# A change to a kernel

A Trainium2 kernel in raw Bass. Each change is traced through the code before it is run; then its result is given, and at the end why.

## The inputs

The reference program's inputs, by name, type and shape:

~~~text
x: float32 [4, 512, 256]
ctx_1024: float32 [4, 512, 256]
g_xattn: float32 [1]
g_ffn: float32 [1]
L0_xattn_Wq: float32 [256, 256]
L0_xattn_bq: float32 [256]
L0_xattn_Wk: float32 [256, 256]
L0_xattn_bk: float32 [256]
L0_xattn_Wv: float32 [256, 256]
L0_xattn_bv: float32 [256]
L0_xattn_Wf: float32 [16, 64]
L0_xattn_bf: float32 [64]
L0_xattn_Wo: float32 [256, 256]
L0_xattn_bo: float32 [256]
L0_ffn_index_b: int32 [512]
L0_ffn_index_t: int32 [512]
L0_ffn_sw1: float32 [128, 256]
L0_ffn_sb1: float32 [128]
L0_ffn_sw2: float32 [128, 256]
L0_ffn_sb2: float32 [128]
L0_ffn_sw3: float32 [256, 128]
L0_ffn_sb3: float32 [256]
L0_ffn_s_ln_g: float32 [128]
L0_ffn_s_ln_b: float32 [128]
L0_ffn_sg_w: float32 [1, 256]
L0_ffn_sg_b: float32 [1]
L0_ffn_eg_w: float32 [8, 256]
L0_ffn_eg_b: float32 [8]
L0_ffn_exp_bias: float32 [8]
L0_ffn_ew1: float32 [8, 128, 256]
L0_ffn_eb1: float32 [8, 128]
L0_ffn_ew2: float32 [8, 128, 256]
L0_ffn_eb2: float32 [8, 128]
L0_ffn_ew3: float32 [8, 256, 128]
L0_ffn_eb3: float32 [8, 256]
L0_ffn_sel_ln_g: float32 [128]
L0_ffn_sel_ln_b: float32 [128]
~~~

## The kernel

This version passes the check below. Parts that the changes do not touch are left out, as marked.

~~~python
from contextlib import ExitStack
import concourse.bass as bass
from concourse import mybir
P = 128
F32 = mybir.dt.float32
F32R = mybir.dt.float32r
BF16 = mybir.dt.bfloat16
I32 = mybir.dt.int32
U32 = mybir.dt.uint32
ALU = mybir.AluOpType
ACT = mybir.ActivationFunctionType
AX_X = mybir.AxisListType.X
# ... lines 13 to 19 stand in the diff
    KD = D // P
    HD, FD = 16, w_f_diag.shape[1] // 8
    PAIRS = D // (2 * HD)
    PG = PAIRS // KD
    H = sw3.shape[0]
    E = w_gate.shape[1] - 1
    EP = E // 2
    MT = index.shape[2]
    M = MT * P
    EC = ew.shape[1]
    ECB = EC // NB
    assert 2 * FD == P and H == P and PG == 4 and T == 4 and MT == 4 and KD == 2 and ECB * NB == EC
    R_BV, R_BF, R_BO, R_GX = 0, D, D + FD, 2 * D + FD
    R_SB, R_GB, R_XB = 0, 2 * H + D, 2 * H + D + E + 1
# ... lines 34 to 40 left out
    with ExitStack() as ctx:
        def sb(name, shape, dt=F32):
            return ctx.enter_context(nc.sbuf_tensor(name, shape, dt))
        def sb_split(name, shape):
            return sb(name + "_hi", shape, F32R), sb(name + "_lo", shape, F32R)
        def sem(name):
            return ctx.enter_context(nc.semaphore(name))
        wq2, wk2, wv2, wo2 = (sb_split(n, [P, KD, D]) for n in ("wq", "wk", "wv", "wo"))
        wf_sb = sb("wf_sb", [P, 8 * FD])
        sw12_2 = sb_split("sw12s", [P, KD, 2 * H])
        sw3_2 = sb_split("sw3s", [P, D])
        ew2 = sb_split("ews", [P, EC, 512])
        rows_sb = sb("rows_sb", [P, rows_a.shape[1]])
        rows2_sb = sb("rows2_sb", [P, rows_b.shape[1]])
        cols_sb = sb("cols_sb", [P, cols.shape[1]])
        pm_sb = sb("pm_sb", [P, part_mask.shape[1]])
        wg_sb = sb("wg_sb", [P, KD, E + 1])
        ident_sb = sb("ident_sb", [P, P])
        ident_bf = sb("ident_bf", [P, P], BF16)
        ones_sb = sb("ones_sb", [P, 2 * HD])
        ones3 = sb("ones3", [P, P], BF16)
        bias3 = sb("bias3", [P, 2 * H + D], BF16)
# ... lines 63 to 69 stand in the diff
        xs = sb("xs", [P, NB * T, D])
        x1 = xs
        ctx_sb = sb("ctx_sb", [P, KD, S])
        ctx2 = sb_split("ctx", [P, KD, S])
        kT2 = sb_split("kT", [P, KD, S])
        vv = sb("vv", [P, T, D])
        x_cur = sb("x_cur", [P, T, D])
        nm_cur = sb("nm_cur", [P, T])
        rs_cur = sb("rs_cur", [P, T])
        xn = sb("xn", [P, T, D])
        xnT2 = sb_split("xnT", [P, KD, S])
        kTf = sb("kTf", [P, KD, S])
        qTf = sb("qTf", [P, KD, S])
        full = sb("full", [P, KD, S])
        kf = sb("kf", [P, T, PAIRS * P])
        kf_sum = sb("kf_sum", [P, PAIRS * P])
        kf_flat = kf[:].rearrange("p t n -> p (t n)")
# ... lines 87 to 93 stand in the diff
        st1 = sb("st1", [P, NB * T, 6])
        mv1 = sb("mv1", [P, NB * T, 2])
        ve = sb("ve", [P, 2 * NB * T])
        nm = sb("nm", [P, 2 * NB * T])
        st2 = sb("st2", [P, T, 6])
        mv2 = sb("mv2", [P, T, 2])
        stage = qf[:]
        sg, hu, hz, zn = (kf[:, 0, 512 * 0:512 * 1], kf[:, 0, 512:1024], kf[:, 1, 0:512], kf[:, 1, 512:1024])
        sg, hu, hz, zn = (a.rearrange("p (t h) -> p t h", t=T) for a in (sg, hu, hz, zn))
        sh, yo = (kf[:, n, :].rearrange("p (t d) -> p t d", t=T) for n in (2, 3))
        z_full = (kf_sum[:, 0:S], kf_sum[:, S:2 * S])
        zT2 = tuple(tuple(a[:, n, :] for a in aT2) for n in range(2))
        st3 = sb("st3", [P, T, 6])
        mv3 = sb("mv3", [P, T, 2])
# ... lines 108 to 110 left out
        xg, shg = (qf[:, 2 * n:2 * n + 2, :].rearrange("p a n -> p (a n)").rearrange("p (t d) -> p t d", t=MT)
                   for n in range(2))
        ebs = qf[:, 4:8, :]
        xgn, base, fin = xs[:, 0:4, :], xs[:, 4:8, :], xs[:, 8:12, :]
        acc_h, acc_y = xs[:, 12:16, :], ctx_sb[:].rearrange("p k (n d) -> p (k n) d", d=D)
        part_h = (x_cur[:], at[:].rearrange("p k (n d) -> p (k n) d", d=D))
# ... lines 117 to 150 left out
        bank = [ctx.enter_context(nc.psum_tensor(f"bank{i}", [P, 512], F32)) for i in range(8)]
# ... lines 152 to 157 left out
        in_wk, in_ctx_a, in_ctx_b, in_ctx, in_pm, in_wv, in_x0, in_x, in_cols, in_rows, in_id, in_wq, in_wf, in_wo, in_ffn, in_moe, in_wg, in_idx, in_ew = (
            sem(n) for n in ("in_wk", "in_ctx_a", "in_ctx_b", "in_ctx", "in_pm", "in_wv", "in_x0", "in_x", "in_cols", "in_rows", "in_id", "in_wq",
                             "in_wf", "in_wo", "in_ffn", "in_moe", "in_wg", "in_idx", "in_ew"))
        x1_stored, sh_stored, out_stored, xg_in, shg_in, scattered = (
            sem(n) for n in ("x1_stored", "sh_stored", "out_stored", "xg_in", "shg_in", "scattered"))
        consts_ready, tanh_ready, tbo_ready, bf_consts, parts = (
            sem(n) for n in ("consts_ready", "tanh_ready", "tbo_ready", "bf_consts", "parts"))
        st1_ready, mv1_ready, ve_ready = (sem(n) for n in ("st1_ready", "mv1_ready", "ve_ready"))
        x_cur_in, cur_ready, held, pool_held, act_held = (
            sem(n) for n in ("x_cur_in", "cur_ready", "held", "pool_held", "act_held"))
        (w_hi, w_lo, ctx0_hi, ctx_hi, ctx_ready, ew_hi, ew_lo, kT_ready, xnT_hi, xnT_ready, qT_ready,
         aT_hi, aT_ready) = (
            sem(n) for n in ("w_hi", "w_lo", "ctx0_hi", "ctx_hi", "ctx_ready", "ew_hi", "ew_lo", "kT_ready",
                             "xnT_hi", "xnT_ready", "qT_ready", "aT_hi", "aT_ready"))
        pe_k, pe_v, pe_xt, pe_q, pe_kf, pe_qf, pe_kv, pe_kvt, pe_den, pe_num, pe_wo = (
            sem(n) for n in ("pe_k", "pe_v", "pe_xt", "pe_q", "pe_kf", "pe_qf", "pe_kv", "pe_kvt", "pe_den", "pe_num", "pe_wo"))
        (xn_ready, xb_ready, v_ready, kf_added, kf_ready, qf_ready, kvs_ready, kvd_zero, kvd_ready,
         den_ready, rden_ready, at_ready, x1_ready) = (
            sem(n) for n in ("xn_ready", "xb_ready", "v_ready", "kf_added", "kf_ready",
                             "qf_ready", "kvs_ready", "kvd_zero", "kvd_ready", "den_ready", "rden_ready", "at_ready",
                             "x1_ready"))
        st2_ready, mv2_ready = (sem(n) for n in ("st2_ready", "mv2_ready"))
        pe_h, pe_zt, pe_y, rows_lo_ready = (sem(n) for n in ("pe_h", "pe_zt", "pe_y", "rows_lo_ready"))
        last_xn_ready = sem("last_xn_ready")
        (sg_ready, hu_ready, hz_ready, st3_ready, mv3_ready, ve3_ready, rs3_ready,
         zn_ready, z_hi, zT_ready, sh_ready, yo_ready) = (
            sem(n) for n in ("sg_ready", "hu_ready", "hz_ready", "st3_ready",
                             "mv3_ready", "ve3_ready", "rs3_ready", "zn_ready", "z_hi", "zT_ready", "sh_ready",
                             "yo_ready"))
        idx_step, idx_ready, dve_g, rsg_ready, xgn_ready, pe_xgt, xgT_hi, xgT_ready, pe_gate, gate_added, sc_ready = (
            sem(n) for n in ("idx_step", "idx_ready", "dve_g", "rsg_ready", "xgn_ready", "pe_xgt", "xgT_hi", "xgT_ready",
                             "pe_gate", "gate_added", "sc_ready"))
        rank_ready, route_step, dif_ready, swt_ready, oh_ready, oh3_ready, pe_oht, ohT_ready, pe_eb, ebs_ready = (
# ... lines 191 to 196 stand in the diff
        (pe_hm, h_part, hs_ready, sgm_ready, dve_m, ve_m_ready, rsm_ready, znm_ready, pe_ztm, zm_hi, zTm_ready,
# ... lines 198 to 203 stand in the diff
        def row2(a, n):
            return rows2_sb[:, a:a + n]
        def col(a):
            return cols_sb[:, a:a + 1]
        def bc(a, n):
            return a.unsqueeze(1).to_broadcast([P, n, a.shape[1]])
        def bcl(a, n):
            return a.unsqueeze(2).to_broadcast([P, a.shape[1], n])
        def staged(n, like):
            a = stage[:, n, :]
            return a.rearrange("p (k n) -> p k n", k=like.shape[1]) if len(like.shape) == 3 else a[:, 0:like.shape[1]]
        SPLITS = [(staged(n, w[0]), w, s_, v) for n, (w, s_, v) in enumerate(
            ((wk2, in_wk, 16), (wv2, in_wv, 16), (wq2, in_wq, 16), (wo2, in_wo, 16),
# ... lines 217 to 219 left out
        def _(sp):
            ctx_v = by_k(ctx_t)
            xv = by_tile(x)
            sp.dma_start(SPLITS[0][0], by_k(w_k)).then_inc(in_wk, 16)
            for k in range(KD):
                sp.dma_start(ctx_sb[:, k, :], ctx_v[:, k, 0:S]).then_inc((in_ctx_a, in_ctx_b)[k], 16)
            sp.dma_start(xs[:, 0:T, :], xv[:, 0:T, :]).then_inc(in_x0, 16)
            for n in range(1, 3):
                sp.dma_start(SPLITS[n][0], by_k((w_v, w_q)[n - 1])).then_inc(SPLITS[n][2], 16)
            sp.dma_start(wf_sb[:], w_f_diag).then_inc(in_wf, 16)
            sp.dma_start(rows_sb[:], rows_a.partition_broadcast(P)).then_inc(in_rows, 16)
            sp.dma_start(rows2_sb[:], rows_b.partition_broadcast(P)).then_inc(in_moe, 16)
            sp.dma_start(SPLITS[3][0], by_k(w_o)).then_inc(in_wo, 16)
            sp.dma_start(SPLITS[4][0], by_k(sw12)).then_inc(in_ffn, 16)
            sp.dma_start(SPLITS[5][0], sw3).then_inc(in_ffn, 16)
            for n in range(3):
                sp.dma_start(eb_st[n * E:n * E + E, :], eb).then_inc(in_moe, 16)
# ... lines 237 to 242 stand in the diff
            def load_batch(b):
                sp.wait_ge(ctx_ready, b + 1)
                sp.dma_start(ctx_sb[:], ctx_v[:, :, bass.ds(b * S, S)]).then_inc(in_ctx, 16)
                sp.wait_ge(ew_lo, ECB * b)
                sp.dma_start(ew_st[:], ew[:, bass.ds(b * ECB, ECB), :]).then_inc(in_ew, 16)
            def store_x1(b):
                sp.wait_ge(x1_ready, 2 * b + 2)
                sp.dma_start(s1[:, bass.ds(b * T, T), :], x1[:, bass.ds(b * T, T), :]).then_inc(x1_stored, 16)
            sp.wait_ge(in_x, 16)
            load_cur(1)
            with sp.Fori(1, NB - 1) as b:
                load_batch(b)
                sp.wait_ge(xn_ready, 4 * b + 4)
# ... lines 256 to 258 left out
            sp.wait_ge(xn_ready, 4 * NB)
            load_cur(0)
            with sp.Fori(1, NB) as b:
                store_x1(b)
            with sp.Fori(0, NB) as b:
                sp.wait_ge(sh_ready, 2 * b + 4)
                sp.dma_start(s2[:, bass.ds(b * T, T), :], sh).then_inc(sh_stored, 16)
                sp.wait_ge(yo_ready, 2 * b + 4)
                sp.dma_start(o[:, bass.ds(b * T, T), :], yo).then_inc(out_stored, 16)
            sp.wait_ge(scattered, 16 * MT)
        @block.tensor
        def _(pe):
            def mm3(dst, lhs, rhs, start, stop):
                pe.matmul(dst, lhs[0], rhs[0], start=start, stop=False)
                pe.matmul(dst, lhs[1], rhs[0], start=False, stop=False)
                return pe.matmul(dst, lhs[0], rhs[1], start=False, stop=stop)
            def cut(pair, *at):
                return tuple(a[at] for a in pair)
            ALL = slice(None)
            def tok(t):
                return slice(t * P, (t + 1) * P)
            def transposes(src, dst, k, done):
                for t in range(T):
                    last = pe.transpose(dst[:, t * P:(t + 1) * P], src[:, t, k * P:(k + 1) * P], ident_sb[:])
# ... lines 283 to 292 left out
            def out_proj(b, dsts):
                pe.wait_ge(aT_ready, 2 * b + 2)
                for n, dst in enumerate(dsts):
                    for t in (2 * n, 2 * n + 1):
                        for k in range(KD):
                            last = mm3(halves(dst)[:, t % 2, :], cut(aT2, ALL, k, tok(t)), cut(wo2, ALL, k),
                                       k == 0, k == KD - 1)
                    last.then_inc(pe_wo, 1)
            def strip(g):
                return slice(32 * g, 32 * g + 32)
            def key_features(b, c):
                for t in range(T):
                    for g in range(PG):
                        last = pe.matmul(quarters(bank[2 + g])[:, t, :], kTf[strip(g), c, tok(t)],
                                         wf_sb[strip(g), tok(g)], start=True, stop=True)
                        if t == T - 1:
                            last.then_inc(pe_kf, 1)
            def query_features(b, c):
                for g in range(PG):
                    pe.matmul(bank[2 + g][:], wf_sb[strip(g), tok(g)], qTf[strip(g), c, :], start=True, stop=True)\
                        .then_inc(pe_qf, 1)
            def attention(b, first):
                if first:
# ... lines 316 to 321 stand in the diff
                    for m in range(KD):
                        last = mm3(bank[6 + m][:], cut(wk2, ALL, k, tok(m)), cut(ctx2, ALL, k), k == 0, k == KD - 1)
                        if k == KD - 1:
                            last.then_inc(pe_k, 1)
                if first:
                    pe.wait_ge(w_lo, W_V)
                for n in range(2):
                    if not first:
                        pe.wait_ge(xnT_hi, 2 * b + 1 + n)
                    for t in (2 * n, 2 * n + 1):
                        for k in range(KD):
                            last = mm3(halves(bank[n])[:, t % 2, :], cut(ctx2, ALL, k, tok(t)), cut(wv2, ALL, k),
                                       k == 0, k == KD - 1)
                    last.then_inc(pe_v, 1)
                if first:
                    pe.wait_ge(in_id, 16)
                    rows_t(0, False, (bank[4], bank[5]))
                if first:
                    pe.wait_ge(w_lo, W_Q)
                pe.wait_ge(xnT_ready, 2 * b + 2)
                for m in range(KD):
                    pe.wait_ge(kT_ready, 2 * b + 1 + m)
                    for k in range(KD):
                        last = mm3(bank[6 + m][:], cut(wq2, ALL, k, tok(m)), cut(xnT2, ALL, k), k == 0, k == KD - 1)
                    last.then_inc(pe_q, 1)
                if first:
# ... lines 348 to 360 left out
                if first:
                    pe.wait_ge(consts_ready, 2)
                for c in range(KD):
                    for t in range(T):
                        for g in range(PG):
                            p = PG * c + g
                            pe.matmul(quarters(bank[6])[32 * g:32 * g + 32, c, :], vv[:, t, 32 * p:32 * p + 32],
                                      kf_pair[:, p, t, :], start=(t == 0), stop=(t == T - 1))
                for c in range(KD):
                    for t in range(T):
                        for g in range(PG):
                            last = pe.matmul(quarters(bank[6])[32 * g:32 * g + 32, KD + c, :], ones_sb[:],
                                             kf_pair[:, PG * c + g, t, :], start=(t == 0), stop=(t == T - 1))
                last.then_inc(pe_kv, 1)
                pe.wait_ge(qf_ready, 8 * b + 4)
                query_features(b, 1)
                pe.wait_ge(kvs_ready, b + 1)
                for n in range(2 * KD):
                    last = pe.transpose(quarters(bank[6])[:, n, :], kvs[:, n, :], ident_sb[:])
                last.then_inc(pe_kvt, 1)
# ... lines 381 to 395 stand in the diff
                attention(b, False)
            def bias(dst, at_):
                pe.matmul(dst, ones3[:], bias3[:, at_:at_ + 256], start=True, stop=False)
            def ffn_up(b, n):
                for t in (2 * n, 2 * n + 1):
                    dst = halves(bank[6 + n])[:, t % 2, :]
                    bias(dst, R_SB)
                    for k in range(KD):
                        last = mm3(dst, cut(ffn_rows2[b], ALL, k, tok(t)), cut(sw12_2, ALL, k), False, k == KD - 1)
                last.then_inc(pe_h, 1)
            def up_again(b):
                if b < NB - 1:
                    pe.wait_ge(xnT_ready, 2 * NB + 2 * b + 2)
                else:
# ... lines 410 to 416 left out
                pe.wait_ge(zn_ready, 4 * b + 4)
                for t in range(T):
                    last = pe.transpose(bank[4][:, t * P:(t + 1) * P], zn[:, t, :], ident_sb[:])
                last.then_inc(pe_zt, 1)
            def ffn_down(b, pairs=(0, 1)):
                pe.wait_ge(zT_ready, b + 1)
                pe.wait_ge(x1_ready, 2 * NB)
                for n in pairs:
                    pe.wait_ge(sh_ready, 2 * b + 1 + n)
                    pe.wait_ge(yo_ready, 2 * b + 1 + n)
                    for t in (2 * n, 2 * n + 1):
                        dst = halves(bank[2 + n])[:, t % 2, :]
                        bias(dst, R_SB + 2 * H)
# ... lines 430 to 436 stand in the diff
            ffn_up(0, 1)
            rows_t(NB + 1, True)
            rows_t(NB + 2, True)
            out_proj(NB - 1, (bank[2], bank[3]))
            up_again(1)
            z_t(0)
            up_again(2)
            ffn_down(0)
            rows_t(NB + 3, True, last_batch=True)
            z_t(1)
            up_again(3)
            ffn_down(1, (0,))
            z_t(2)
            ffn_down(1, (1,))
            ffn_down(2)
# ... lines 452 to 463 left out
            def expert_up(t, j):
# ... lines 465 to 468 left out
                for k in range(KD):
                    last = mm3(bank[j][:], cut(xgT2, ALL, k, tok(t)), cut(ew2, ALL, k * EP + j), k == 0, k == KD - 1)
# ... lines 471 to 529 left out
        def _(act):
            act.sem_inc(sh_ready, 2)
            act.sem_inc(sh_stored, 16)
            def weight_hi(n):
                st, w, s_, v = SPLITS[n]
                act.wait_ge(s_, v)
                act.activation(w[0][:], st, ACT.Copy).then_inc(w_hi, 1)
            def split_evac(dst, m, src, hi_sem, b=None):
                kw = {} if b is None else {"bias": b}
                f = ACT.Copy if b is None else ACT.Identity
                act.activation(dst[0][:, m, :], src[:], f, **kw)
                act.activation(full[:, m, :], src[:], f, **kw).then_inc(hi_sem, 1)
            weight_hi(0)
            for k in range(KD):
                act.wait_ge((in_ctx_a, in_ctx_b)[k], 16)
                act.activation(ctx2[0][:, k, :], ctx_sb[:, k, :], ACT.Copy).then_inc(ctx0_hi, 1)
            for n in range(1, 3):
                weight_hi(n)
            def rows_evac(n, low_taken, total, src=(bank[0], bank[1]), dst=xnT2):
                for k in range(KD):
# ... lines 550 to 552 left out
                    split_evac(dst, k, src[k], xnT_hi)
            def keys_evac(b, first):
                for m in range(KD):
                    act.wait_ge(pe_k, 2 * b + 1 + m)
                    act.activation(kTf[:, m, :], bank[6 + m][:], ACT.Identity, bias=col(C_BK + m)).then_inc(kT_ready, 1)
            def output_hi(b, v_total, between=None):
                act.wait_ge(pe_v, v_total)
                act.sem_inc(act_held, 1)
                for c in range(KD):
# ... lines 562 to 564 left out
                    act.activation(aT2[0][:, c, :], at[:, c, :], ACT.Copy).then_inc(aT_hi, 1)
            def expert_hi(b):
                act.wait_ge(in_ew, 16 * b + 16)
                act.sem_inc(act_held, 1)
                for n in range(ECB):
                    act.activation(ew2[0][:, b * ECB + n, :], ew_st[:, n, :], ACT.Copy).then_inc(ew_hi, 1)
            def attention(b, first):
                if first:
                    act.wait_ge(in_rows, 16)
                    act.activation(tanh_g[:], row(R_GX, 2), ACT.Tanh).then_inc(tanh_ready, 1)
                    act.wait_ge(tanh_ready, 1)
                    act.wait_ge(in_cols, 16)
                    keys_evac(b, first)
# ... lines 578 to 581 left out
                else:
                    keys_evac(b, first)
                    output_hi(b - 1, 2 * b + 2)
                for m in range(KD):
                    act.wait_ge(pe_q, 2 * b + 1 + m)
                    act.activation(qTf[:, m, :], bank[6 + m][:], ACT.Identity, bias=col(C_BQ + m)).then_inc(qT_ready, 1)
                for j in range(2 * T):
                    act.wait_ge(kf_added, 8 * b + j + 1)
                    part = kf_flat[:, j * 512:j * 512 + 512]
                    act.activation(part, part, ACT.Relu).then_inc(kf_ready, 1)
                for p in range(PAIRS):
                    if p == 2:
                        expert_hi(b)
                    if p == 4:
                        act.wait_ge(pe_kv, b + 1)
                        act.activation(kvs[:], quarters(bank[6]), ACT.Copy).then_inc(kvs_ready, 1)
                    act.wait_ge(pe_qf, 8 * b + p + 1)
                    if first and p == 0:
# ... lines 600 to 610 stand in the diff
            def rows_hi(n):
                for k in range(KD):
                    act.wait_ge(pe_xt, 2 * n + 1 + k)
                    act.activation(ffn_rows2[n - NB][0][:, k, :], bank[k][:], ACT.Copy).then_inc(xnT_hi, 1)
            def gate_sigmoid(b, n, first=False):
                act.wait_ge(pe_h, 2 * b + 1 + n)
                if not first:
                    act.wait_ge(hz_ready, 2 * b)
                act.activation(sg[:, 2 * n:2 * n + 2, :], halves(bank[6 + n])[:, :, 0:H], ACT.Sigmoid).then_inc(sg_ready, 1)
            def z_evac(b):
                act.wait_ge(pe_zt, b + 1)
                act.activation(z_full[b % 2], bank[4][:], ACT.Identity, bias=col(C_SB), scale=col(C_SG))
                act.activation(zT2[b % 2][0], bank[4][:], ACT.Identity, bias=col(C_SB), scale=col(C_SG)).then_inc(z_hi, 1)
            def shared_evac(b, pairs=(0, 1)):
                for n in pairs:
                    act.wait_ge(pe_y, 2 * b + 1 + n)
                    act.wait_ge(sh_stored, 16 * b + 16)
                    act.activation(sh[:, 2 * n:2 * n + 2, :], halves(bank[2 + n]), ACT.Copy).then_inc(sh_ready, 1)
            def first_gates():
                gate_sigmoid(0, 0, True)
                gate_sigmoid(0, 1, True)
                rows_evac(NB + 1, xnT_ready, 2 * NB + 1, dst=kT2)
# ... lines 633 to 648 left out
            for k in range(KD):
                act.wait_ge(pe_xgt, k + 1)
                act.activation(full[:, k, :], bank[k][:], ACT.Copy).then_inc(xg_full, 1)
            for k in range(KD):
                act.activation(xgT2[0][:, k, :], bank[k][:], ACT.Copy).then_inc(xgT_hi, 1)
# ... lines 654 to 657 left out
            act.activation(ohT[:], bank[7][:].bitcast(BF16)[0:3 * E, 0:MT * P].rearrange("p (t q) -> p t q", t=MT),
                           ACT.Copy).then_inc(ohT_ready, 1)
# ... lines 660 to 663 left out
            def pick(t, banks, made, dst, free, done):
                if t >= 2:
                    act.wait_ge(free, t - 1)
                for j in range(2):
                    act.wait_ge(made, EP * t + j + 1)
                    for par in range(2):
                        act.activation(dst[t % 2][:, 2 * j + par, :], halves(banks(j))[:, par, :], ACT.Copy,
# ... lines 671 to 675 left out
            def expert_bias(t):
                act.wait_ge(pe_eb, t + 1)
                act.activation(ebs[:, t, :], bank[7][:], ACT.Copy).then_inc(ebs_ready, 1)
# ... lines 679 to 681 left out
            def expert_z(t):
# ... lines 683 to 686 left out
                act.activation(zfm[:, t % 2, :], bank[4][:, 0:P], ACT.Identity, bias=col(C_EB), scale=col(C_EG))
                act.activation(zTm2[0][:, t % 2, :], bank[4][:, 0:P], ACT.Identity, bias=col(C_EB), scale=col(C_EG))\
# ... lines 689 to 705 left out
        def _(dve):
            def low(dst, whole, hi, done):
                return dve.tensor_tensor(dst, whole, hi.bitcast(F32), ALU.subtract).then_inc(done, 1)
            def stats(src, st, mv, n, st_sem, mv_sem, total, by_register):
                for t in range(n):
                    last = dve.bn_stats(st[:, t, :], src(t))
# ... lines 712 to 725 left out
            def x_stats(b):
                stats(lambda t: xs[:, T * b + t, :], st1[:, T * b:T * b + T, :], mv1[:, T * b:T * b + T, :], T,
                      st1_ready, mv1_ready, b + 1, False)
                dve.tensor_scalar(ve[:, T * b:T * b + T], mv1[:, T * b:T * b + T, 1], LN_EPS, None, ALU.add)\
                   .then_inc(ve_ready, 1)
                dve.tensor_scalar(nm[:, T * b:T * b + T], mv1[:, T * b:T * b + T, 0], -1.0, None, ALU.mult)\
                   .then_inc(ve_ready, 1)
            def bf16_parts(whole, dst, m1, m2, count):
                for n, m in enumerate((m1, m2)):
                    dve.tensor_copy(dst, whole).then_inc(parts, 1)
                    dve.wait_ge(parts, count + 2 * n + 1)
                    dve.scalar_tensor_tensor(whole, dst, m, whole, ALU.mult, ALU.add).then_inc(parts, 1)
                    dve.wait_ge(parts, count + 2 * n + 2)
                dve.tensor_copy(dst, whole).then_inc(parts, 1)
            dve.sem_inc(yo_ready, 2)
            dve.sem_inc(out_stored, 16)
# ... lines 742 to 748 stand in the diff
                ins.then_inc(sem_, 1)
                dve.wait_ge(sem_, step[0])
            weight_lo(0)
            for k in range(KD):
                dve.wait_ge(ctx0_hi, k + 1)
                low(ctx2[1][:, k, :], ctx_sb[:, k, :], ctx2[0][:, k, :], ctx_ready)
            dve.wait_ge(in_x0, 16)
            x_stats(0)
            for n in range(1, 3):
                weight_lo(n)
            dve.wait_ge(in_id, 16)
            dve.tensor_copy(ident_bf[:], ident_sb[:]).then_inc(bf_consts, 1)
            dve.wait_ge(in_pm, 16)
            dve.tensor_copy(ones3[:], pm_sb[:, 0:1].to_broadcast([P, P])).then_inc(bf_consts, 1)
            dve.wait_ge(in_moe, 64)
            bf16_parts(row2(R_SB, 2 * H + D), bias3[:], pm_sb[:, 1:2], pm_sb[:, 2:3], 0)
            for n in range(3, 6):
                weight_lo(n)
            bf16_parts(eb_st[:], eb3p[:], pm_sb[0:3 * E, 3:4], pm_sb[0:3 * E, 4:5], 5)
# ... lines 768 to 774 stand in the diff
                    low(aT2[1][:, c, :], at[:, c, :], aT2[0][:, c, :], aT_ready)
            def residual(b, srcs):
                for n, src in enumerate(srcs):
                    dve.wait_ge(xb_ready, b + 1)
                    dve.wait_ge(pe_wo, 2 * b + 1 + n)
                    rows = bass.ds(b * T + 2 * n, 2)
                    dve.scalar_tensor_tensor(x1[:, rows, :], halves(src), tanh_g[:, 0:1], xs[:, rows, :], ALU.mult, ALU.add)\
                       .then_inc(x1_ready, 1)
            def x1_stats(b):
                dve.wait_ge(x1_ready, 2 * b + 2)
                dve.sem_inc(held, 1)
                stats(lambda t: x1[:, b * T + t, :], st2, mv2, T, st2_ready, mv2_ready, b + 1, True)
                rows = bass.ds(b * T + NB * T, T)
                dve.tensor_scalar(ve[:, rows], mv2[:, :, 1], LN_EPS, None, ALU.add).then_inc(ve_ready, 1)
                dve.tensor_scalar(nm[:, rows], mv2[:, :, 0], -1.0, None, ALU.mult).then_inc(ve_ready, 1)
                dve.wait_ge(ve_ready, 2 * b + 2 * NB + 2)
            def index_rows():
                dve.wait_ge(in_idx, 16)
                for n, size in ((0, NB), (1, S)):
# ... lines 794 to 796 left out
                    link(idx_step, dve.tensor_tensor(v, v, neg, ALU.add))
# ... lines 798 to 800 left out
                link(idx_step, dve.scalar_tensor_tensor(idf[:, 6, :], idf[:, 0, :], float(S), idf[:, 1, :], ALU.mult, ALU.add))
                link(idx_step, dve.tensor_copy(gidx[:], idf[:, 6, :]))
                link(idx_step, dve.tensor_tensor(idf[:, 7, :], idf[:, 4, :], idf[:, 5, :], ALU.mult))
                link(idx_step, dve.tensor_scalar(idf[:, 7, :], idf[:, 7, :], -float(N), float(N), ALU.mult, ALU.add))
                link(idx_step, dve.tensor_tensor(idf[:, 6, :], idf[:, 6, :], idf[:, 7, :], ALU.add))
# ... lines 806 to 808 left out
            def attention(b, first):
                for n in range(2):
                    dve.wait_ge(pe_v, 2 * b + 1 + n)
                    dve.tensor_tensor(vv[:, 2 * n:2 * n + 2, :], halves(bank[n]), bc(row(R_BV, D), 2), ALU.add)\
                       .then_inc(v_ready, 1)
                if not first:
                    output_lo(b - 1)
                    residual(b - 1, (bank[0], bank[1]))
                for j in range(2 * T):
                    dve.wait_ge(pe_kf, 8 * b + j + 1)
                    dve.tensor_tensor(kf_flat[:, j * 512:j * 512 + 512].rearrange("p (h f) -> p h f", f=FD),
                                      bank[2 + j % 4][:].rearrange("p (h f) -> p h f", f=FD), bc(row(R_BF, FD), 8),
                                      ALU.add).then_inc(kf_added, 1)
                if first:
                    dve.wait_ge(in_x, 16)
                    for n in range(1, NB):
                        x_stats(n)
                else:
                    x1_stats(b - 1)
                for n in range(ECB):
# ... lines 829 to 846 stand in the diff
                attention(b, False)
            output_lo(NB - 1)
            def swiglu(b):
                for n in range(2):
                    two = slice(2 * n, 2 * n + 2)
                    dve.wait_ge(sg_ready, 2 * b + 1 + n)
                    dve.tensor_tensor(hu[:, two, :], halves(bank[6 + n])[:, :, 0:H], sg[:, two, :], ALU.mult)\
                       .then_inc(hu_ready, 1)
                    dve.wait_ge(hu_ready, 2 * b + 1 + n)
                    dve.tensor_tensor(hz[:, two, :], halves(bank[6 + n])[:, :, H:2 * H], hu[:, two, :], ALU.mult)\
                       .then_inc(hz_ready, 1)
            def swiglu_stats(b):
                dve.wait_ge(hz_ready, 2 * b + 2)
                dve.sem_inc(held, 1)
                stats(lambda t: hz[:, t, :], st3, mv3, T, st3_ready, mv3_ready, b + 1, True)
                dve.tensor_scalar(ve3[:], mv3[:, :, 1], LN_EPS, None, ALU.add).then_inc(ve3_ready, 1)
                dve.tensor_scalar(nm3[:], mv3[:, :, 0], -1.0, None, ALU.mult).then_inc(ve3_ready, 1)
            def swiglu_norm(b, first):
                dve.wait_ge(rs3_ready, b + 1)
                dve.wait_ge(ve3_ready, 2 * b + 2)
                if not first:
                    dve.wait_ge(pe_zt, b)
                for t in range(T):
                    dve.tensor_scalar(zn[:, t, :], hz[:, t, :], nm3[:, t:t + 1], rs3[:, t:t + 1], ALU.add, ALU.mult)\
                       .then_inc(zn_ready, 1)
            def last_rows():
                dve.wait_ge(cur_ready, 4 * NB)
                dve.wait_ge(pe_xt, 4 * NB - 2)
                for t in range(T):
                    dve.tensor_scalar(xn[:, t, :], x1[:, (NB - 1) * T + t, :], nm_cur[:, t:t + 1], rs_cur[:, t:t + 1],
                                      ALU.add, ALU.mult).then_inc(last_xn_ready, 1)
# ... lines 878 to 882 left out
            def shared_out(b, pairs=(0, 1)):
                for n in pairs:
                    dve.wait_ge(sh_ready, 2 * b + 3 + n)
                    dve.wait_ge(out_stored, 16 * b + 16)
                    dve.scalar_tensor_tensor(yo[:, 2 * n:2 * n + 2, :], halves(bank[2 + n]), tanh_g[:, 1:2],
                                             x1[:, bass.ds(b * T + 2 * n, 2), :], ALU.mult, ALU.add).then_inc(yo_ready, 1)
# ... lines 889 to 912 left out
            link(dve_g, dve.tensor_scalar(veg[:], mvg[:, :, 1], LN_EPS, None, ALU.add))
# ... lines 914 to 916 left out
            for t in range(MT):
                last = dve.tensor_scalar(xgn[:, t, :], xg[:, t, :], nmg[:, t:t + 1], rsg[:, t:t + 1], ALU.add, ALU.mult)
# ... lines 919 to 926 left out
            dve.tensor_tensor(lg[:], bank[7][:, 0:MT * (E + 1)].rearrange("p (t e) -> p t e", t=MT),
                              bc(row2(R_GB, E + 1), MT), ALU.add).then_inc(gate_added, 1)
# ... lines 929 to 932 left out
            link(route_step, dve.tensor_tensor(sx[:], sc[:, :, 0:E], bc(row2(R_XB, E), MT), ALU.add))
# ... lines 934 to 949 left out
            def select(t, banks, made, start, acc, done, rest, rest_half, total_sem):
                for j in (2, 3):
                    dve.wait_ge(made, EP * t + j + 1)
                    for par in range(2):
                        src, slot = halves(banks(j))[:, par, :], acc[:, 2 * (t % 2) + par, :]
                        w = oh[:, t, 2 * j + par:2 * j + par + 1]
                        if j == 3:
                            dve.wait_ge(done, 4 * t + par + 1)
                            ins = dve.scalar_tensor_tensor(slot, src, w, slot, ALU.mult, ALU.add)
                        elif par:
                            ins = dve.tensor_scalar(slot, src, w, None, ALU.mult)
                        else:
                            ins = dve.scalar_tensor_tensor(slot, src, w, start, ALU.mult, ALU.add)
# ... lines 963 to 965 left out
                dve.tensor_tensor(odd, even, odd, ALU.add).then_inc(total_sem, 1)
                dve.wait_ge(total_sem, t + 1)
                dve.wait_ge(rest_half, t + 1)
                return dve.tensor_tensor(even, odd, rest[t % 2][:, 0, :], ALU.add)
            step[0] = 0
            def expert_hidden(t):
# ... lines 972 to 981 left out
                dve.tensor_scalar(vem[:, t:t + 1], mvm[:, t, 1:2], LN_EPS, None, ALU.add).then_inc(ve_m_ready, 1)
                link(dve_m, dve.tensor_scalar(nmm[:, t:t + 1], mvm[:, t, 0:1], -1.0, None, ALU.mult))
            def expert_norm(t):
# ... lines 985 to 988 left out
                dve.tensor_scalar(znm[:, i, :], hzm[:, i, :], nmm[:, t:t + 1], rsm[:, t:t + 1], ALU.add, ALU.mult)\
                   .then_inc(znm_ready, 1)
            def combine(t):
# ... lines 992 to 995 left out
                dve.scalar_tensor_tensor(fin[:, t, :], acc_y[:, 2 * (t % 2), :], cw[:, 0, t:t + 1], base[:, t, :],
                                         ALU.mult, ALU.add).then_inc(fin_ready, 1)
# ... lines 998 to 1006 left out
        def _(pool):
            pool.dma_start(idx_i[:], index).then_inc(in_idx, 16)
            pool.dma_start(cols_sb[:], cols).then_inc(in_cols, 16)
            pool.dma_start(ident_sb[:], ident).then_inc(in_id, 16)
            pool.dma_start(pm_sb[:], part_mask).then_inc(in_pm, 16)
            def norm_prepare(n):
                pool.wait_ge(ve_ready, 2 * n + 2)
                pool.sem_inc(pool_held, 1)
                rows = bass.ds(n * T, T)
                pool.tensor_tensor(rs_cur[:], ve[:, rows], neg_half[:, 0:T], ALU.pow).then_inc(cur_ready, 1)
                pool.tensor_tensor(nm_cur[:], nm[:, rows], ones_sb[:, 0:T], ALU.mult).then_inc(cur_ready, 1)
            def norm_rows(n, src):
                pool.wait_ge(cur_ready, 2 * n + 2)
                if src is x_cur:
                    pool.wait_ge(x_cur_in, 16 * n)
                if src is not xs:
                    pool.wait_ge(pe_xt, 2 * n)
                pool.sem_inc(pool_held, 1)
                for t in range(T):
                    pool.tensor_scalar(xn[:, t, :], src[:, t, :], nm_cur[:, t:t + 1], rs_cur[:, t:t + 1],
                                       ALU.add, ALU.mult).then_inc(xn_ready, 1)
# ... lines 1028 to 1033 left out
            def attention(b, first):
                if first:
# ... lines 1036 to 1038 left out
                else:
# ... lines 1040 to 1042 left out
                    pool.tensor_scalar(ctx2[0][:], ctx_sb[:], 1.0, 0.0, ALU.mult, ALU.add).then_inc(ctx_hi, 1)
                    pool.wait_ge(ctx_hi, b)
                    pool.tensor_tensor(ctx2[1][:], ctx_sb[:], ctx2[0][:].bitcast(F32), ALU.subtract).then_inc(ctx_ready, 1)
                rows = bass.ds(b * T, T)
                for m in range(KD):
                    low(xnT2, m, b, xnT_hi, xnT_ready)
                if first:
                    pool.wait_ge(tbo_ready, 1)
                pool.tensor_tensor(xs[:, rows, :], xs[:, rows, :], bc(tbo[:], T), ALU.add).then_inc(xb_ready, 1)
# ... lines 1052 to 1100 left out
            def half(t, part, picked, two, done):
                rows = part[t % 2]
                pool.wait_ge(picked, 4 * t + 4)
                pool.tensor_tensor(rows[:, 0:2, :], rows[:, 0:2, :], rows[:, 2:4, :], ALU.add).then_inc(two, 1)
                pool.wait_ge(two, t + 1)
                pool.tensor_tensor(rows[:, 0, :], rows[:, 0, :], rows[:, 1, :], ALU.add).then_inc(done, 1)
            def half_hidden(t):
                half(t, part_h, h_pick, h_two, h_half)
            def half_down(t):
                half(t, part_y, y_pick, y_two, y_half)
            def base_rows(t):
# ... lines 1112 to 1114 left out
                pool.tensor_scalar(base[:, t, :], shg[:, t, :], cw[:, 1, t:t + 1], 0.0, ALU.mult, ALU.add)\
                    .then_inc(base_step, 1)
                pool.wait_ge(base_step, t + 1)
                pool.tensor_tensor(base[:, t, :], base[:, t, :], xg[:, t, :], ALU.add).then_inc(base_ready, 1)
# ... lines 1119 to 1157 left out
def kernel(**inputs):
    import numpy as np
    import concourse.bacc as bacc
    from concourse.bass_utils import run_bass_kernel_spmd as run
    a = {k.replace("L0_xattn_", "").replace("L0_ffn_", ""): np.asarray(v) for k, v in inputs.items()}
    f32 = np.float32
    NB, S, D = a["x"].shape
    HD, FD = a["Wf"].shape
    E, H = a["eb1"].shape
    M = a["index_b"].shape[0]
    wf = np.zeros((P, 8 * FD), f32)
    for h in range(8):
        wf[HD * h:HD * h + HD, FD * h:FD * h + FD] = a["Wf"]
    rows_a = np.concatenate([a["bv"], a["bf"], a["bo"], a["g_xattn"], a["g_ffn"]])[None, :]
    rows_b = np.concatenate([a["sb1"], a["sb2"], a["sb3"], a["eg_b"], a["sg_b"], a["exp_bias"]])[None, :]
    cols = np.stack([a["bq"][:P], a["bq"][P:], a["bk"][:P], a["bk"][P:], np.tile(a["bf"], 2), a["s_ln_g"],
                     a["s_ln_b"], a["sel_ln_g"], a["sel_ln_b"]], axis=1)
    up = np.concatenate([a["ew1"], a["ew2"]], axis=1).transpose(2, 0, 1).reshape(2, P, E // 2, 4 * H)
    up = up.transpose(1, 0, 2, 3).reshape(P, E, 4 * H)
    down = a["ew3"].transpose(2, 0, 1).reshape(P, E // 2, 2 * D)
# ... lines 1178 to 1183 stand in the diff
        "w_q": a["Wq"], "w_k": a["Wk"], "w_v": a["Wv"], "w_o": a["Wo"], "w_f_diag": wf, "rows_a": rows_a, "rows_b": rows_b,
        "cols": cols,
        "sw12": np.concatenate([a["sw1"].T, a["sw2"].T], axis=1),
        "sw3": a["sw3"].T,
        "w_gate": np.concatenate([a["eg_w"], a["sg_w"]], axis=0).T,
        "ew": np.concatenate([up, down], axis=1),
        "eb": np.concatenate([a["eb1"], a["eb2"], a["eb3"]], axis=1),
# ... lines 1191 to 1196 stand in the diff
    args = [nc.dram_tensor(k, v.shape, mybir.dt.from_np(v.dtype), kind="ExternalInput").ap() for k, v in arrays.items()]
    out = nc.dram_tensor("out", (NB * S, D), F32, kind="ExternalOutput").ap()
    flamingo_block(nc, *args, out)
    r = run(nc, [arrays], core_ids=[0])
    return r.results[0]["out"].reshape(NB, S, D)
~~~

## The check

Each version is built for the chip and then run in the instruction-level simulator with its race detector on. The run must end, and the outputs must be finite and agree with the reference within bounds. A version can fail by a data race, a semaphore race, a deadlock, NaN or inf, wrong values, a read of memory that it has not written, or a refusal by the build. The simulator fills memory that was never written with NaN and refuses most reads of bytes that still belong to an earlier tile. The race detector takes semaphore waits and drains, with what follows from them, as order. Queue order serves between TensorE's matmuls and transposes, except in the row-tile case below; on another engine it does not order a compute instruction's write after an earlier compute instruction's read, whatever the distance. It also counts as data races, when nothing orders them, two engines on one PSUM bank and 32-partition quadrant, reads included; two matmuls from different row tiles of one tiling mode into one bank and quadrant; and two Pool instructions in which different Q7 cores both read or both write the same 16 partitions, the cores being counted from each operand's start partition. A wait on an engine's compute instruction covers its earlier compute instructions. Most reads of SBUF or PSUM bytes last written under another tensor's name are refused, padding included.

## Change 1, to the kernel above

~~~diff
--- before.py
+++ after.py
@@ -13,7 +13,7 @@
 LN_EPS = 1e-5
 ATT_EPS = 1e-8
 def flamingo_block(nc, x, ctx_t, w_q, w_k, w_v, w_o, w_f_diag, rows_a, rows_b, cols, sw12, sw3, w_gate, ew, eb, index,
-                   ident, part_mask, out):
+                   ident, part_mask, head_rows, out):
     NB, S, D = 4, 512, x.shape[1]
     N = NB * S
     T = S // P
@@ -63,7 +63,6 @@
         eb3p = sb("eb3p", [3 * E, 512], BF16)
         eb_st = sb("eb_st", [3 * E, 512])
         neg_half = sb("neg_half", [P, 16])
-        att_eps = sb("att_eps", [P, 1])
         tanh_g = sb("tanh_g", [P, 2])
         table = sb("table", [P, 1])
         tbo = sb("tbo", [P, D])
@@ -87,7 +86,11 @@
         kf_pair = kf_flat.rearrange("p (q t f) -> p q t f", q=PAIRS, t=T)
         qf = sb("qf", [P, PAIRS, S])
         kvs = sb("kvs", [P, 2 * KD, P])
-        kvd = sb("kvd", [P, 2 * KD, PG, 2 * HD])
+        kvd = sb("kvd", [P, KD, PG, 2 * HD])
+        ksd = sb("ksd", [P, PAIRS, 2 * HD])
+        den = sb("den", [P, P])
+        rden = sb("rden", [P, P])
+        sel_sb = sb("sel_sb", [P, KD, P])
         at = sb("at", [P, KD, S])
         aT2 = ctx2
         ew_st = sb("ew_st", [P, ECB, 512])
@@ -191,6 +194,7 @@
             sem(n) for n in ("rank_ready", "route_step", "dif_ready", "swt_ready", "oh_ready", "oh3_ready", "pe_oht",
                              "ohT_ready", "pe_eb", "ebs_ready"))
         cw_ready, base_step = sem("cw_ready"), sem("base_step")
+        in_sel, den_kept, pe_rb = sem("in_sel"), sem("den_kept"), sem("pe_rb")
         (h_pick, h_two, h_half, y_pick, y_two, y_half, f_step) = (
             sem(n) for n in ("h_pick", "h_two", "h_half", "y_pick", "y_two", "y_half", "f_step"))
         h_sum, y_sum, xg_full = sem("h_sum"), sem("y_sum"), sem("xg_full")
@@ -198,6 +202,7 @@
          pe_ym, y_part, base_ready, fin_ready) = (
             sem(n) for n in ("pe_hm", "h_part", "hs_ready", "sgm_ready", "dve_m", "ve_m_ready", "rsm_ready", "znm_ready",
                              "pe_ztm", "zm_hi", "zTm_ready", "pe_ym", "y_part", "base_ready", "fin_ready"))
+        rb_bank = (6, 3, 5, 7)
         block = ctx.enter_context(nc.Block())
         def row(a, n):
             return rows_sb[:, a:a + n]
@@ -237,6 +242,7 @@
             sp.dma_start(xs[:, T:NB * T, :], xv[:, T:NB * T, :]).then_inc(in_x, 16)
             sp.dma_start(ew_st[:], ew[:, 0:ECB, :]).then_inc(in_ew, 16)
             sp.dma_start(wg_sb[:], by_k(w_gate)).then_inc(in_wg, 16)
+            sp.dma_start(sel_sb[:], head_rows).then_inc(in_sel, 16)
             s1, s2, o = by_tile(scratch_x1), by_tile(scratch_sh), by_tile(out)
             def load_cur(b):
                 sp.dma_start(x_cur[:], xs[:, bass.ds(b * T, T), :]).then_inc(x_cur_in, 16)
@@ -316,6 +322,7 @@
                     pe.wait_ge(w_lo, W_K)
                 if not first:
                     pe.wait_ge(ctx_ready, b + 2)
+                    pe.wait_ge(den_ready, T * b)
                 for k in range(KD):
                     if first:
                         pe.wait_ge(ctx_ready, k + 1)
@@ -381,15 +388,28 @@
                 if not first:
                     pe.wait_ge(x1_ready, 2 * b)
                 rows_t(b + 1, False)
-                pe.wait_ge(kvd_ready, 2 * b + 2)
-                for n in (1, 0):
-                    for c in range(KD):
-                        if n:
-                            pe.wait_ge(qf_ready, 8 * b + 6 + 2 * c)
-                        for g in range(PG):
-                            last = pe.matmul(bank[2 + 2 * c + n][32 * g:32 * g + 32, :], kvd[:, KD * n + c, g, :],
-                                             qf[:, PG * c + g, :], start=True, stop=True)
-                        last.then_inc(pe_den if n else pe_num, 1)
+                pe.wait_ge(kvd_ready, 4 * b + 4)
+                pe.wait_ge(qf_ready, 8 * b + 8)
+                for p in range(PAIRS):
+                    for t in range(T):
+                        last = pe.matmul(bank[7][32 * t:32 * t + 32, 0:P], ksd[:, p, :], qf[:, p, tok(t)],
+                                         start=(p == 0), stop=(p == PAIRS - 1))
+                last.then_inc(pe_den, 1)
+                for c in range(KD):
+                    for g in range(PG):
+                        last = pe.matmul(bank[2 + 2 * c][32 * g:32 * g + 32, :], kvd[:, c, g, :], qf[:, PG * c + g, :],
+                                         start=True, stop=True)
+                    last.then_inc(pe_num, 1)
+                if first:
+                    pe.wait_ge(in_sel, 16)
+                pe.wait_ge(rden_ready, b + 1)
+                for c in range(KD):
+                    for t in range(T):
+                        rows = slice(32 * t, 32 * t + 32)
+                        last = pe.matmul(bank[rb_bank[t]][:, c * P:(c + 1) * P], sel_sb[rows, c, :], rden[rows, :],
+                                         start=True, stop=True)
+                        if c:
+                            last.then_inc(pe_rb, 1)
             attention(0, True)
             pe.wait_ge(w_lo, W_O)
             with pe.Fori(1, NB) as b:
@@ -430,7 +450,7 @@
                         last = mm3(dst, cut(zT2[b % 2], ALL, tok(t)), cut(sw3_2, ALL), False, True)
                     last.then_inc(pe_y, 1)
             pe.wait_ge(w_lo, W_SW3)
-            pe.wait_ge(bf_consts, 3)
+            pe.wait_ge(bf_consts, 2)
             pe.wait_ge(parts, 5)
             pe.wait_ge(xnT_ready, 2 * NB + 2)
             ffn_up(0, 0)
@@ -600,11 +620,11 @@
                         act.wait_ge(w_lo, W_SW3)
                     act.activation(qf[:, p, :], bank[2 + p % 4][:], ACT.Relu, bias=col(C_BF)).then_inc(qf_ready, 1)
                 rows_evac(b + 1, xnT_ready, 2 * b + 1)
-                for c in range(KD):
-                    act.wait_ge(pe_den, 2 * b + c + 1)
-                    if first and c == 0:
-                        act.wait_ge(bf_consts, 1)
-                    act.activation(at[:, c, :], bank[3 + 2 * c][:], ACT.Identity, bias=att_eps[:]).then_inc(den_ready, 1)
+                for t in range(T):
+                    act.wait_ge(pe_rb, T * b + t + 1)
+                    act.activation(at[:, :, t * P:(t + 1) * P],
+                                   bank[rb_bank[t]][:, 0:KD * P].rearrange("p (c q) -> p c q", c=KD), ACT.Copy)\
+                       .then_inc(den_ready, 1)
             attention(0, True)
             with act.Fori(1, NB) as b:
                 attention(b, False)
@@ -742,7 +762,7 @@
             dve.memset(neg_half[:], -0.5).then_inc(consts_ready, 1)
             dve.memset(ones_sb[:], 1.0).then_inc(consts_ready, 1)
             dve.memset(kvd[:], 0.0).then_inc(kvd_zero, 1)
-            dve.memset(att_eps[:], ATT_EPS).then_inc(bf_consts, 1)
+            dve.memset(ksd[:], 0.0).then_inc(kvd_zero, 1)
             step = [0]
             def link(sem_, ins):
                 step[0] += 1
@@ -768,7 +788,7 @@
             dve.wait_ge(tanh_ready, 1)
             dve.tensor_scalar(tbo[:], row(R_BO, D), tanh_g[:, 0:1], None, ALU.mult).then_inc(tbo_ready, 1)
             dve.wait_ge(in_rows, 16)
-            dve.wait_ge(kvd_zero, 1)
+            dve.wait_ge(kvd_zero, 2)
             def output_lo(b):
                 for c in range(KD):
                     dve.wait_ge(aT_hi, 2 * b + c + 1)
@@ -829,18 +849,24 @@
                     dve.wait_ge(ew_hi, b * ECB + n + 1)
                     low(ew2[1][:, b * ECB + n, :], ew_st[:, n, :], ew2[0][:, b * ECB + n, :], ew_lo)
                 dve.wait_ge(pe_kvt, b + 1)
-                src = bank[6][:].rearrange("p (n g d) -> p (n g) d", n=2 * KD, g=PG)
-                dst = kvd[:].rearrange("p n g d -> p (n g) d")
+                src = bank[6][:].rearrange("p (n d) -> p n d", d=2 * HD)
+                dst = kvd[:].rearrange("p c g d -> p (c g) d")
+                ksf = ksd[:].rearrange("p q d -> p (q d)")
                 for a in range(2):
-                    dve.tensor_copy(dst[64 * a:64 * a + 64, :, HD * a:HD * a + HD],
-                                    src[64 * a:64 * a + 64, :, HD * a:HD * a + HD]).then_inc(kvd_ready, 1)
+                    half = slice(64 * a, 64 * a + 64)
+                    dve.tensor_copy(ksf[half, a:a + 34 * (PAIRS - 1) + 1:34], bank[6][half, KD * P:4 * P:2 * HD])\
+                       .then_inc(kvd_ready, 1)
+                    dve.tensor_copy(dst[half, :, HD * a:HD * a + HD], src[half, 0:PAIRS, HD * a:HD * a + HD])\
+                       .then_inc(kvd_ready, 1)
                 if first:
                     index_rows()
+                dve.wait_ge(pe_den, b + 1)
+                dve.tensor_scalar(den[:], bank[7][:, 0:P], ATT_EPS, None, ALU.add).then_inc(den_kept, 1)
+                dve.wait_ge(den_kept, b + 1)
+                dve.reciprocal(rden[:], den[:]).then_inc(rden_ready, 1)
                 for c in range(KD):
-                    dve.wait_ge(den_ready, 2 * b + c + 1)
-                    dve.reciprocal(at[:, c, :], at[:, c, :]).then_inc(rden_ready, 1)
-                    dve.wait_ge(rden_ready, 2 * b + c + 1)
                     dve.wait_ge(pe_num, 2 * b + c + 1)
+                    dve.wait_ge(den_ready, T * b + T)
                     dve.tensor_tensor(at[:, c, :], bank[2 + 2 * c][:], at[:, c, :], ALU.mult).then_inc(at_ready, 1)
             attention(0, True)
             with dve.Fori(1, NB) as b:
@@ -1178,6 +1204,8 @@
     part = np.arange(P)
     part_mask = np.stack([part < 3, -1 * (part >= 1), -1 * (part >= 2), -1 * (part >= E), -1 * (part >= 2 * E)],
                          axis=1).astype(f32)
+    row, half, col = np.arange(P)[:, None, None], np.arange(2)[None, :, None], np.arange(P)[None, None, :]
+    head_rows = (row % 32 == 8 * half + col // HD).astype(f32)
     arrays = {
         "x": a["x"].reshape(NB * S, D),
         "ctx_t": a["ctx_1024"].reshape(NB * S, D).T,
@@ -1191,6 +1219,7 @@
         "index": np.stack([a["index_b"].reshape(M // P, P).T, a["index_t"].reshape(M // P, P).T], axis=1),
         "ident": np.eye(P, dtype=f32),
         "part_mask": part_mask,
+        "head_rows": head_rows,
     }
     arrays = {f"in_{k}": np.ascontiguousarray(v) for k, v in arrays.items()}
     nc = bacc.Bacc("TRN2", target_bir_lowering=False, num_devices=1)
~~~

### Trace

1. Inventory, in diff order.
 - Signature: new DRAM input `head_rows`.
 - Buffers: `att_eps` goes; `kvd` shrinks to [P,2,4,32]; new `ksd` [P,8,32], `den`, `rden` [P,128], `sel_sb` [P,2,128].
 - Semaphores `in_sel`, `den_kept`, `pe_rb`; table `rb_bank = (6, 3, 5, 7)`.
 - SP: one more load, into `sel_sb`.
 - PE start of attention: wait `den_ready >= T*b` when not first.
 - PE end of attention: denominators into bank 7, numerators into banks 2 and 4, broadcast matmuls into banks 6, 3, 5, 7.
 - PE tail: `bf_consts` 3 becomes 2.
 - ACT: four copies from `rb_bank` into `at`.
 - DVE: memset of `ksd`, `kvd_zero` 2, copies into `ksd` and `kvd`, `den`, reciprocal, new waits before the product.
 - Host: `head_rows` built and passed.

2. Space and shapes. `kvd` drops 1024 B and `att_eps` 4 B. Added are `ksd` 1024, `den` 512, `rden` 512, `sel_sb` 1024. Net growth is about 2 KiB per partition; the full total cannot be formed. `head_rows` has shape (128,2,128), which matches `sel_sb`.

3. Is the placement in `ksd` right? `ksf[half, a:a+34*7+1:34]` names columns a+34i, i=0..7, which is 32i+(2i+a): pair i, column 2i+a. The last is 239 < 256. The source `bank[6][half, 256:512:32]` has 8 columns, 256+32i = 256+128c+32g with i=4c+g, the key sum of pair i. Half `a` holds the 64 features of head a of the pair. The off-head half stays zero from the memset, and DVE waits `kvd_zero` 2, which both memsets must supply. Correct.

4. Denominator matmul. For p=0..7 and t=0..3, K=128, M=32, N=128, output `bank[7][32t:32t+32, 0:P]`. `start` at p=0 clears only the quadrant written, by the Trainium skill's PSUM page, so the four open groups do not clear each other. All 128 rows of columns 0..127 are written. Row 32t+h holds head h; rows 16..31 are 0, and with 1e-8 added the reciprocal is 1e8, finite. No NaN from there.

5. Broadcast matmul. `row % 32 == 8*half + col//HD` picks head 8c+col//16 in strip t; unused rows contribute 0*1e8 = 0. Output is [128 channels, 128 tokens] at column c*128. ACT reads `[:, 0:256]` as (c q) into `at[:, :, tP:(t+1)P]`. Both c are written before `pe_rb` rises: the increment stands on c=1, and PE matmuls complete in order. Values agree with the old division.

6. Row tiles. K=32 at strip t uses row tile t, each in its own bank. Bank 3 had g=1 and now t=1; bank 5 had g=3 from `query_features` and now t=2. Do these overlap? `pe.wait_ge(qf_ready, 8 * b + 8)` stands between, and ACT raised it only after `pe_qf`. The next key features write bank 5 from tile 3 after `den_ready`, T*b, which follows `pe_rb`. Ordered both ways.

7. Bank readers before the new writes. Bank 6 was read by DVE for `kvd`/`ksd`: four increments per batch, and PE waits `kvd_ready` 4b+4 (b=0: 4; b=3: 16). Banks 3 and 5 were read by ACT for qf, covered by 8b+8. Bank 7 is read into `den`, and PE waits `rden_ready` b+1, which follows `den_kept`. Closed.

8. SBUF reuse. `den` at b+1 over the reciprocal's read at b: DVE waits `pe_den` b+2, and PE passed `rden_ready` b+1 before that. `rden` over PE's read: the same `pe_den` covers the earlier broadcasts. `ksd` is rewritten after `pe_kvt` of the next batch, later than the denominators. `sel_sb` is read after `in_sel` 16.

9. Counts. `den_ready` gives 4 per batch; DVE waits 4b+4, PE 4b at the next batch. `bf_consts` now gets `ident_bf` and `ones3`, total 2; PE waits 2. The cycle PE den → DVE rden → PE broadcast → ACT copy → DVE product has no backward wait, so it moves.

10. Batch to batch: keys write banks 6 and 7 right at the start. At b=1 PE waits `den_ready` 4, which is all four ACT copies of batch 0; at b=3 it waits 12. That guards reads of batches 0..2.

11. What guards the reads of batch 3? There is no further attention, hence no wait for `den_ready` 16 on PE. After the last broadcasts PE runs:
 `pe.wait_ge(w_lo, W_SW3)`, `pe.wait_ge(bf_consts, 2)`, `pe.wait_ge(parts, 5)`, `pe.wait_ge(xnT_ready, 2 * NB + 2)`, `ffn_up(0, 0)`.
 `ffn_up` goes straight to `bias(dst, R_SB)` with dst in `bank[6]`; `ffn_up(0, 1)` follows into `bank[7]`.
 ACT at b=3 waits `pe_rb` 13 and then reads `bank[6][:, 0:256]`, and waits 16 for bank 7.

12. Does `xnT_ready` 10 imply those reads? On ACT, `rows_evac(b + 1, ...)` for b=3 raises `xnT_hi` for rows NB before the loop over `pe_rb`. The low part waits on that hi count, so 10 can be reached with no ACT copy of batch 3 done. `w_lo`, `bf_consts` and `parts` come from early set-up. The Pool lines for that low part are left out; nothing printed gives them a link to `den_ready`. Nor can they need `out_proj(NB - 1)`, since that comes after this wait on PE.

13. Was bank 6 safe here before? Its last readers in a batch were DVE's `kvd` copies, waited for by `kvd_ready`; denominators lived in banks 3 and 5, and bank 3 is reused only by `out_proj`, after `aT_ready`. The new ACT reads of 6 and 7 are what the tail does not cover. The overlap is real too: PE has nothing to hold it after the eighth broadcast, while ACT's copy of bank 6 has barely begun.

14. Forecast. Arithmetic, counts and the in-loop hazards hold. The fault expected is a PE write of bank 6 (then 7) in `ffn_up(0, ...)` unordered with ACT's last-batch reads of the same bank and quadrants: a PSUM data race. The residual doubt is an unseen Pool wait.

Verdict before the run: it fails with a data race (chance of passing: 10 in 100).

### Result

The version failed with a data race.

~~~text
PsumBankConflict: PSUM bank conflict (core 0): Activation READ(bank6) and the earlier PE WRITE(bank6) both use PSUM bank 6, partitions 0-31, and nothing orders them: the earlier instruction is PE instruction #930 and engine Activation is only synchronized with PE instructions through #925.
Prior Instruction I-712 :  PE Matmult out=[dt.float32@bank6_set:[[512, 128], [1, 256]]] in=[dt.float32r@sw12s_hi_set:[[512, 128], [1, 256]], dt.float32r@xnT_hi_set:[[1024, 128], [1, 128]]] start_tensor_calc=False stop_tensor_calc=False tile_size=(128, 128) tile_position=(0, 0) 
Current Instruction I-1459 : ACT Activation wait:S[pe_rb]>=R[Activation_tmp_1456] out=[dt.float32@at_set:[[1024, 128], [512, 2], [1, 128]]] in=[dt.float32@bank6_set:[[512, 128], [1, 256]], 0, 1, 0] func=ActivationFunctionType.Copy  update:S[den_ready]++1
~~~

## Trying a fix

Step 11 found it. PE #930 is the `mm3` write of `ffn_up(0, 0)` into bank 6; Activation's `t = 0` copy into `at`, gated by `pe_rb`, knows PE only through #925. Before `ffn_up(0, 0)`, PE needs `den_ready` 16, all sixteen copies; this covers bank 7 too.

~~~diff
--- before.py
+++ after.py
@@ -452,4 +452,5 @@
             pe.wait_ge(w_lo, W_SW3)
             pe.wait_ge(bf_consts, 2)
+            pe.wait_ge(den_ready, T * NB)
             pe.wait_ge(parts, 5)
             pe.wait_ge(xnT_ready, 2 * NB + 2)
~~~

Four copies in each of four batches give exactly 16, so the wait orders all last-batch reads before the tail writes banks 6 and 7. The copies need only broadcasts issued earlier on PE, so no printed cycle arises. No space is added. The remaining risk is a later fault hidden by this one, such as a left-out wait on `bf_consts` or a left-out bank use. Chance of passing: 86 in 100.

The patched version passed the check.

The pass confirms that `den_ready` 16 closes the race; no chip ran it. The patch cures the fault by waiting for ACT's reads. It holds `ffn_up(0, 0)` for all four last-batch copies, though bank 6 needs only the first, count 13. "need only broadcasts issued earlier on PE" is too narrow: ACT runs `rows_evac(b + 1, xnT_ready, 2 * b + 1)` first. The left-out `bf_consts` risk did not appear.

## Why change 1 failed

The rule comes from the check: two engines on one PSUM bank and quadrant must be ordered, reads included. Before the change `kvd_ready` covered bank 6's last readers, and ACT read the denominators from banks 3 and 5, which `ffn_up` does not write. A chip could be harmed: where the two accesses overlap in time, the Trainium skill's PSUM page gives error 1004 and wrong read data. A write that landed before ACT's read would put FFN sums into `at`.

The trace in hindsight. Steps 11 and 12 decided it.

Step 13 is false in "bank 3 is reused only by `out_proj`": `key_features` writes `bank[2 + g]` in the next batch, and `ffn_down` writes `halves(bank[2 + n])`, which is bank 3 for n=1. The finding does not rest on it.

Step 12 left open what the left-out Pool lines do; the message settles that they do not order the reported pair. Step 13's "ACT's copy of bank 6 has barely begun" was a timing guess; the message shows the missing order, not that duration. The second place named, bank 7, was not reported by the run, and the patched version covers it with the same wait.

To carry over. When a change adds late readers of a PSUM bank inside a batch loop and guards them at the top of the next batch, check the code after the loop too: its first write to that bank must be ordered after the last batch's reads of it, by a wait already there or a new one. Here the loop's last wait is for 12; 13 would cover bank 6, and 16 covers all four copies.
